# A change to a kernel

A Trainium2 kernel in raw Bass. Each change is traced through the code before it is run; then its result is given, and at the end why.

## The inputs

From the reference program:

~~~python
kernel_name = 'mk_xattn_ffn_d1_seqx_r4_8e2e26'
~~~

The reference program's inputs, by name, type and shape:

~~~text
x: float32 [4, 512, 256]
ctx_768: float32 [4, 512, 192]
L0_xattn_Wq: float32 [256, 256]
L0_xattn_bq: float32 [256]
L0_xattn_Wk: float32 [192, 256]
L0_xattn_bk: float32 [256]
L0_xattn_Wv: float32 [192, 256]
L0_xattn_bv: float32 [256]
L0_ffn_Wr: float32 [8, 256]
L0_ffn_W1: float32 [8, 1024, 256]
L0_ffn_b1: float32 [8, 1024]
L0_ffn_W2: float32 [8, 256, 1024]
L0_ffn_b2: float32 [8, 256]
~~~

## The kernel

This version passes the check below. Parts that the changes do not touch are left out, as marked.

~~~python
import math
from contextlib import ExitStack
import concourse.bass as bass
from concourse import mybir
F32 = mybir.dt.float32
F16 = mybir.dt.float16
BF16 = mybir.dt.bfloat16
I32 = mybir.dt.int32
ALU = mybir.AluOpType
ACT = mybir.ActivationFunctionType
AX = mybir.AxisListType
P = 128
B, LQ, D = 4, 512, 256
LK, TXT = 512, 192
E, M = 8, 1024
EPS = 1e-5
LEAST = -3e38
SCALE = float(D) ** -0.5
QT = LQ // P
KT = LK // P
NT = B * QT
DC = D // P
MC = M // P
TXT2 = TXT - P
FEAT = TXT + 1
PART = [P, FEAT - P]
N = NT * P
META = 4
ROW = D + META
TR = 2 * P
REGION = TR + N
UNITS = 2 * E
RING = 4
STAGE = list(range(RING + 1)) + [(u - RING - 1) % RING for u in range(RING + 1, UNITS)]
XBUF = 3
WARM2 = 5
WARM3 = 6
MQ = MC // 4
FIRST_E = E - 1
MINI = -(-((B - 2) * LQ - FIRST_E * (P - 1)) // P)
EARLY = -(-(2 * (B - 1) * LQ - MINI * P - E * (TR - 1)) // TR)
BLOCKS = (2 * N - MINI * P - EARLY * TR + E * (P - 1)) // P
SINGLES = E - 1
PAIRS = (BLOCKS - SINGLES) // 2
LATE = PAIRS + SINGLES
SLOTS = EARLY + LATE + MINI
FIRST_LATE = MINI + EARLY
TURNED = range(MINI, FIRST_LATE)
SEG = 2 * E
XB = 2
MB = 4
WARM = 14
def expert_tiles():
    pairs = list(range(EARLY + PAIRS))
    singles = list(range(EARLY + PAIRS, EARLY + LATE))
    alone = EARLY + PAIRS - SINGLES - 1
    first = list(range(EARLY + LATE, SLOTS))
    return first + pairs[:alone] + [s for both in zip(pairs[alone:-1], singles) for s in both] + pairs[-1:]
TILES = expert_tiles()
NTILES = len(TILES)
def is_pair(t):
    return TILES[t] < EARLY + PAIRS
def halves(t):
    return 2 if is_pair(t) else 1
def width(t):
    return P * halves(t)
def chunks(t):
    return MQ * 2 // halves(t)
def groups(t):
    return MC // chunks(t)
BEFORE = [sum(halves(k) for k in range(t)) for t in range(NTILES + 1)]
GROUPS = [sum(groups(k) for k in range(t)) for t in range(NTILES + 1)]
def projection_order():
    def steps(name, b, count):
        return [(name, b, k) for k in range(count)]
    values = steps("v", 0, KT)
    order = steps("a", 0, DC) + steps("qb", 0, 1) + values[0:1] + steps("xt", 0, DC)
    order += values[1:3] + steps("q", 0, DC) + values[3:4]
    for b in range(B):
        order += steps("sum", 2 * b, 1)
        if b:
            order += steps("x2t", b - 1, DC)
        if b:
            order += steps("logits", b - 1, 1)
        if b + 1 < B:
            order += steps("xt", b + 1, DC) + steps("q", b + 1, DC)
        if b:
            order += steps("rank", b - 1, 1)
        order += steps("sum", 2 * b + 1, 1)
        if b + 1 < B:
            order += steps("v", b + 1, KT)
    order += steps("x2t", B - 1, DC) + steps("logits", B - 1, 1) + steps("rank", B - 1, 1)
    return {use: n for n, use in enumerate(order)}
def taken_by_vector(use):
    return use[0] in ("rank", "sum", "qb") or use[0:2] == ("v", 0)
def build(nc, x, ctxT, WqT, bq, WkT, WvB, WrT, W1T, b1, W2T, b2, rows, out):
    uses = projection_order()
    with ExitStack() as ctx:
        def psum(name, shape, dt=F32):
            return ctx.enter_context(nc.psum_tensor(name, shape, dt))
        def sem(name):
            return ctx.enter_context(nc.semaphore(name))
        def sb(name, shape, dt=F32, scope=ctx):
            return scope.enter_context(nc.sbuf_tensor(name, shape, dt))
        w1h = sb("w1h", [P, E, DC * M], F16)
        w1l = sb("w1l", [P, E, DC * M], F16)
        w2h = sb("w2h", [P, E, MC * D], F16)
        w2l = sb("w2l", [P, E, MC * D], F16)
        ident = sb("ident", [P, P])
        before = sb("before", [P, P], BF16)
        ones = sb("ones", [P, P], BF16)
        busy = sb("busy", [P, LQ], BF16)
        ones32 = sb("ones32", [P, P])
        half = sb("half", [P, NT])
        euler = sb("euler", [P, QT])
        rank8 = sb("rank8", [P, QT, E])
        token = sb("token", [P, NT], I32)
        lane = sb("lane", [P, 2])
        spare = sb("spare", [P, 2], I32)
# ... lines 120 to 127 left out
        none = sb("none", [P, SEG])
        sq = sb("sq", [P, UNITS, 2])
        total = sb("total", [P, UNITS, 2])
        bound = sb("bound", [P, UNITS, 2])
        power = sb("power", [P, UNITS, 2], I32)
# ... lines 133 to 177 left out
        def sa(name, shape, dt=F32):
            return sb(name, shape, dt, attn)
# ... lines 180 to 201 left out
        def sm(name, shape, dt=F32):
            return sb(name, shape, dt, moe)
        g = sm("g", [P, MC, TR])
        b2_sb = sm("b2_sb", [P, E, D])
# ... lines 206 to 211 left out
        moe.close()
        proj = [psum(f"proj{i}", [P, 512]) for i in range(2)]
        s_ps = [psum(f"s_ps{i}", [P, 512]) for i in range(2)]
        t_ps = [psum(f"t_ps{i}", [P, 512]) for i in range(2)]
        o_ps = [psum(f"o_ps{i}", [P, 512]) for i in range(2)]
        h_ps = [s_ps[0], s_ps[1], t_ps[0], t_ps[1]]
        y_ps = o_ps
        wqk_in = sem("wqk_in")
        wv_in = sem("wv_in")
# ... lines 221 to 230 left out
        b1q_ready = sem("b1q_ready")
        proj_full = sem("proj_full")
        proj_free = [sem(f"proj_free{i}") for i in range(2)]
        stats1_ready = sem("stats1_ready")
        stats2_ready = sem("stats2_ready")
        ln_var = sem("ln_var")
        ln_rstd = sem("ln_rstd")
        xn_ready = sem("xn_ready")
        ln2_var = sem("ln2_var")
        ln2_rstd = sem("ln2_rstd")
        xn2_ready = sem("xn2_ready")
        s_full = sem("s_full")
        max_ready = sem("max_ready")
        p_ready = sem("p_ready")
        t_full = sem("t_full")
        pt_ready = sem("pt_ready")
        inv_ready = sem("inv_ready")
        o_full = sem("o_full")
        x2_ready = sem("x2_ready")
        gap_ready = sem("gap_ready")
        ratio_ready = sem("ratio_ready")
        row_split = sem("row_split")
        pads_set = sem("pads_set")
        chosen_ready = sem("chosen_ready")
        gate_ready = sem("gate_ready")
        sent = [sem(f"sent{i}") for i in range(2)]
        staged_in = [sem(f"staged_in{i}") for i in range(RING + 1)]
        squared = sem("squared")
        scale_ready = sem("scale_ready")
        high_ready = sem("high_ready")
        low_ready = sem("low_ready")
        chain = sem("chain")
        tables_ready = sem("tables_ready")
        spare_set = sem("spare_set")
        stored = sem("stored")
        added = sem("added")
        xt_in = [sem(f"xt_in{i}") for i in range(XB)]
        meta_in = [sem(f"meta_in{i}") for i in range(MB)]
        h_full = sem("h_full")
        g_ready = sem("g_ready")
        gs_ready = sem("gs_ready")
        y_full = sem("y_full")
        y_ready = sem("y_ready")
        g_high = sem("g_high")
        y_biased = sem("y_biased")
        gated = sem("gated")
        warmed = sem("warmed")
        def bank_of(*use):
            return proj[uses[use] % 2]
        def unit_tiles(u):
            e = u // 2
            return (w1h[:, e, :], w1l[:, e, :]) if u % 2 == 0 else (w2h[:, e, :], w2l[:, e, :])
        def rows_in(t):
            return 16 * (t // XB + 1)
        def metas_in(t):
            return 16 * (t // MB + 1)
        def split_of(t, m):
            return GROUPS[t] + m // chunks(t) + 1
        block = ctx.enter_context(nc.Block())
        @block.sync
        def _(sp):
            def load_unit(u):
                earlier = [k for k in range(u) if STAGE[k] == STAGE[u]]
                if earlier:
                    sp.wait_ge(low_ready, earlier[-1] + 1)
                src = W1T[u // 2] if u % 2 == 0 else W2T[u // 2]
                c = DC if u % 2 == 0 else MC
                sp.dma_start(stages[STAGE[u]].rearrange("p (c n) -> p c n", c=c),
                             src.rearrange("(c p) n -> p c n", p=P)).then_inc(staged_in[STAGE[u]], 16)
            def load_ctx(b):
                if b >= 2:
                    sp.wait_ge(s_full, QT * (b - 1))
                sp.dma_start(ctx_sb[b % 2][:, 0, :], ctxT[b, 0:P, :]).then_inc(ctx_in[b % 2], 16)
                sp.dma_start(ctx_sb[b % 2][0:TXT2, 1, :], ctxT[b, P:TXT, :]).then_inc(ctx_in[b % 2], 16)
            def load_x(b):
                if b >= XBUF:
                    sp.wait_ge(xn2_ready, b - XBUF + 1)
                    sp.wait_ge(stored, 16 * (b - XBUF + 1))
                sp.dma_start(x_sb[b % XBUF], x[b].rearrange("(t p) d -> p t d", p=P)).then_inc(x_in[b % XBUF], 16)
# ... lines 310 to 322 left out
            load_unit(4)
            sp.wait_ge(proj_full, uses["qb", 0, 0] + 1)
            load_x(2)
            for u in range(5, UNITS):
# ... lines 327 to 333 left out
            def load_rows(t):
                if t >= XB:
                    sp.wait_ge(h_full, GROUPS[t - XB + 1])
                if t >= MB:
                    sp.wait_ge(added, 16 * BEFORE[t - MB + 1])
                slot, wide = TILES[t], width(t)
                first = sp.value_load(row_of[0:1, slot:slot + 1], min_val=0, max_val=E * REGION - wide)
                sp.dma_start_transpose(xT[:, t % XB, :, 0:wide],
                                       rows[bass.ds(first, wide), 0:D].bitcast(F16)).then_inc(xt_in[t % XB], 16)
                sp.dma_start(xm[:, t % MB, 0:halves(t), :],
                             rows[bass.ds(first, wide), D:ROW].rearrange("(h p) d -> p h d", p=P)).then_inc(meta_in[t % MB], 16)
# ... lines 345 to 401 left out
            def rsqrt(which, b, var, done):
                pool.wait_ge(var, b + 1)
                nc.gpsimd.tensor_tensor(rstd[:, which, b * QT:(b + 1) * QT], vare[:, which, b * QT:(b + 1) * QT],
                                        half[:, b * QT:(b + 1) * QT], ALU.pow).then_inc(done, 1)
            def second_over_first(b):
                pool.wait_ge(gap_ready, b + 1)
                nc.gpsimd.tensor_tensor(ratio[:], euler[:], gap[:], ALU.pow).then_inc(ratio_ready, 1)
            def send_rows(b, k, tiles=range(QT)):
                pool.wait_ge(gate_ready, b + 1)
                pool.wait_ge(row_split, 2 * (b + 1))
                for q in tiles:
                    pool.indirect_dma_start(out=rows, out_offset=bass.IndirectOffsetOnAxis(ap=place[:, b, k, q:q + 1], axis=0),
                                            in_=send[b % 2][:, q, :], in_offset=None).then_inc(sent[b % 2], 16)
# ... lines 415 to 434 left out
            def scatter(t):
                for r in range(halves(t)):
                    pool.wait_ge(y_ready, BEFORE[t] + r + 1)
                    if r == 0:
                        pool.wait_ge(added, 16 * (BEFORE[t] + r))
                    pool.indirect_dma_start(out=out, out_offset=bass.IndirectOffsetOnAxis(
                                                ap=xm[:, t % MB, r, META - 1:META].bitcast(I32), axis=0),
                                            in_=y2[:, t % 2, r, :], in_offset=None, compute_op=ALU.add).then_inc(added, 16)
# ... lines 443 to 454 left out
        def _(pe):
            pe.wait_ge(busy_set, 1)
            for k in range(WARM):
                nc.tensor.matmul(o_ps[0][:], busy[:, 0:P], busy[:], start=True, stop=True)
            def begin(use):
                n = uses[use]
                if n >= 2:
                    pe.wait_ge(proj_free[n % 2], n // 2)
                return proj[n % 2]
            def taken(use):
                pe.wait_ge(proj_free[uses[use] % 2], uses[use] // 2 + 1)
            def fold():
                pe.wait_ge(wqk_in, 32)
                for c in range(DC):
                    bank = begin(("a", 0, c))
                    for k in range(DC):
                        i = nc.tensor.matmul(bank[:, 0:FEAT], wqT_sb[:, k, c * P:(c + 1) * P], wkT_sb[:, k, 0:FEAT],
                                             start=(k == 0), stop=(k == DC - 1))
                    i.then_inc(proj_full, 1)
                pe.wait_ge(b_in, 32)
                bank = begin(("qb", 0, 0))
                for c in range(2):
                    for k in range(DC):
                        i = nc.tensor.matmul(bank[0:PART[c], c:c + 1], wkT_sb[:, k, c * P:c * P + PART[c]], bq_sb[:, k:k + 1],
                                             start=(k == 0), stop=(k == DC - 1))
                i.then_inc(proj_full, 1)
            def values(b, chunks=range(KT)):
                pe.wait_ge(ctx_in[b % 2], 32 * (b // 2 + 1))
                for k in chunks:
                    bank = begin(("v", b, k))
                    for t in range(2):
                        i = nc.tensor.matmul(bank[:, 0:D], ctx_sb[b % 2][0:PART[t], t, k * P:(k + 1) * P],
                                             wv_sb[0:PART[t], t, :], start=(t == 0), stop=(t == 1))
                    i.then_inc(proj_full, 1)
            def turn_rows(name, b, src):
                for c in range(DC):
                    bank = begin((name, b, c))
                    for q in range(QT):
                        i = nc.tensor.transpose(bank[:, q * P:(q + 1) * P], src[:, q, c * P:(c + 1) * P], ident[:])
                    i.then_inc(proj_full, 1)
            def turn_x(b):
                pe.wait_ge(xn_ready, b + 1)
                turn_rows("xt", b, xn)
            def queries(b):
                taken(("xt", b, 0))
                taken(("xt", b, 1))
                for c in range(2):
                    bank = begin(("q", b, c))
                    for t in range(DC):
                        i = nc.tensor.matmul(bank[0:PART[c], 0:LQ], a_sb[:, t, c * P:c * P + PART[c]], normT[:, t, :],
                                             start=(t == 0), stop=(t == DC - 1))
                    i.then_inc(proj_full, 1)
            def scores(b, q):
                n = QT * b + q
                if q == 0:
                    taken(("q", b, 0))
                    taken(("q", b, 1))
                if n >= 2:
                    pe.wait_ge(p_ready, n - 1)
                for c in range(DC):
                    i = nc.tensor.matmul(s_ps[n % 2][:, 0:LK], qT[0:PART[c], c, q * P:(q + 1) * P], ctx_sb[b % 2][0:PART[c], c, :],
                                         start=(c == 0), stop=(c == DC - 1))
                i.then_inc(s_full, 1)
            def turn_probs(b, q):
                n = QT * b + q
                pe.wait_ge(p_ready, n + 1)
                if n >= 2:
                    pe.wait_ge(pt_ready, n - 1)
                for k in range(KT):
                    i = nc.tensor.transpose(t_ps[n % 2][:, k * P:(k + 1) * P], probs[:, n % 2, k * P:(k + 1) * P], ident[:])
                i.then_inc(t_full, 1)
            def attend(b, q):
                n = QT * b + q
                pe.wait_ge(pt_ready, n + 1)
                if n >= 2:
                    pe.wait_ge(x2_ready, n - 1)
                for k in range(KT):
                    i = nc.tensor.matmul(o_ps[n % 2][:, 0:D], probsT[:, n % 2, k, :], v_sb[:, k, :],
                                         start=(k == 0), stop=(k == KT - 1))
                i.then_inc(o_full, 1)
            def turn_normal(b):
                pe.wait_ge(xn2_ready, b + 1)
                turn_rows("x2t", b, xn2)
            def logits(b):
                pe.wait_ge(wr_in, 16)
                bank = begin(("logits", b, 0))
                taken(("x2t", b, 0))
                taken(("x2t", b, 1))
                for q in range(QT):
                    for c in range(DC):
                        i = nc.tensor.matmul(bank[:, q * E:(q + 1) * E], normT[:, c, q * P:(q + 1) * P],
                                             wr_sb[:, c, :], start=(c == 0), stop=(c == DC - 1))
                i.then_inc(proj_full, 1)
            def ranks(b):
                bank = begin(("rank", b, 0))
                pe.wait_ge(chosen_ready, b + 1)
                m = chosen[:].rearrange("p q e -> p (q e)")
                n = QT * E
                nc.tensor.matmul(bank[:, 0:n], before[:], m, start=True, stop=False, skip_group_check=True)
                for k in range(1, QT):
                    nc.tensor.matmul(bank[:, k * E:n], ones[:], m[:, 0:n - k * E], start=False, stop=False,
                                     skip_group_check=True)
                for k in range(QT):
                    i = nc.tensor.matmul(bank[:, n:n + E], ones[:], m[:, k * E:(k + 1) * E], start=False,
                                         stop=(k == QT - 1), skip_group_check=True)
                i.then_inc(proj_full, 1)
            def add_all(e):
                pe.wait_ge(squared, 2 * (e + 1))
                bank = begin(("sum", e, 0))
                nc.tensor.matmul(bank[:, 0:4], ones32[:], sq[:, 2 * e:2 * e + 2, :].rearrange("p u c -> p (u c)"),
                                 start=True, stop=True).then_inc(proj_full, 1)
            def keep_warm(n, bank=o_ps[0]):
                for k in range(n):
                    nc.tensor.matmul(bank[:], busy[:, 0:P], busy[:], start=True, stop=True)
            fold()
            pe.wait_ge(wv_in, 32)
            pe.wait_ge(ones_row, 2)
            values(0, range(0, 1))
            pe.wait_ge(consts, 1)
            keep_warm(WARM2)
            turn_x(0)
            values(0, range(1, 3))
            pe.wait_ge(qb_ready, 1)
            queries(0)
            values(0, range(3, KT))
            pe.wait_ge(b1q_ready, 1)
            for b in range(B):
                last = b == B - 1
                scores(b, 0)
                if not b:
                    add_all(0)
                scores(b, 1)
                if b:
                    add_all(2 * b)
                    turn_normal(b - 1)
# ... lines 590 to 595 left out
                scores(b, 3)
                if not last:
                    turn_x(b + 1)
                turn_probs(b, 2)
                attend(b, 1)
                if last:
                    ranks(b - 1)
                    add_all(2 * b + 1)
                else:
                    queries(b + 1)
                turn_probs(b, 3)
                if b and not last:
                    ranks(b - 1)
                attend(b, 2)
                if not last:
                    add_all(2 * b + 1)
                attend(b, 3)
                if not last:
                    values(b + 1)
            def hidden(t, e, piece):
                m, part = piece // 2, piece % 2
                if piece == 0:
                    pe.wait_ge(xt_in[t % XB], rows_in(t))
                group = GROUPS[t] + m // chunks(t)
                if m % chunks(t) == 0 and part == 0 and group >= 4:
                    pe.wait_ge(g_ready, group - 3)
                to = (m % chunks(t)) * width(t)
                for k in range(part * 3, part * 3 + 3):
                    w, x_at = ((w1h, 0), (w1h, DC), (w1l, 0))[k // DC]
                    c = k % DC
                    at = c * M + m * P
                    i = nc.tensor.matmul(h_ps[group % 4][:, to:to + width(t)],
                                         w[:, bass.ds(e, 1), at:at + P].rearrange("p a n -> p (a n)"),
                                         xT[:, t % XB, x_at + c, 0:width(t)],
                                         start=(k == 0), stop=(k == 3 * DC - 1))
                if m % chunks(t) == chunks(t) - 1 and part == 1:
                    i.then_inc(h_full, 1)
            def second(t, e, r, m):
                n = BEFORE[t] + r
                if m == 0 and n >= 2:
                    pe.wait_ge(y_biased, n - 1)
                if r == 0 and m % chunks(t) == 0:
# ... lines 638 to 645 left out
            def expert(t):
                slot = TILES[t]
                return pe.value_load(expert_of[0:1, slot:slot + 1], min_val=0, max_val=E - 1)
            pe.wait_ge(tables_ready, 1)
            now = expert(0)
# ... lines 651 to 653 left out
            for t in range(NTILES):
# ... lines 655 to 660 left out
                if t + 1 < NTILES:
# ... lines 662 to 667 left out
                    for piece in range(2 * MC):
                        hidden(t + 1, then, piece)
                for r in range(halves(t) if t != 1 else 0):
                    for m in range(MC):
                        second(t, now, r, m)
# ... lines 673 to 678 left out
        def _(act):
            act.dma_start(bq_sb[:], bq).then_inc(b_in, 16)
            act.dma_start(b1_sb[:], b1).then_inc(b_in, 16)
            def take(use, out_ap, in_ap, bias=None, scale=1.0):
                n = uses[use]
                if taken_by_vector(use):
                    return
                act.wait_ge(proj_full, n + 1)
                if bias is None:
                    nc.scalar.activation(out_ap, in_ap, ACT.Copy, scale=scale).then_inc(proj_free[n % 2], 1)
                else:
                    nc.scalar.activation(out_ap, in_ap, ACT.Identity, bias=bias, scale=scale).then_inc(proj_free[n % 2], 1)
            def soft(b, q):
                n = QT * b + q
                act.wait_ge(max_ready, n + 1)
                if n >= 2:
                    act.wait_ge(t_full, n - 1)
                nc.scalar.activation(probs[:, n % 2, :], s_ps[n % 2][:, 0:LK], ACT.Exp, bias=negmax[:, n:n + 1],
                                     accum_out=rowsum[:, n:n + 1]).then_inc(p_ready, 1)
            def take_turned(b, q):
                n = QT * b + q
                act.wait_ge(t_full, n + 1)
                if n >= 2:
                    act.wait_ge(o_full, n - 1)
                nc.scalar.activation(probsT[:, n % 2, :, :].rearrange("p a b -> p (a b)"), t_ps[n % 2][:],
                                     ACT.Copy).then_inc(pt_ready, 1)
            def square(u):
                act.wait_ge(staged_in[STAGE[u]], 16 * STAGE[0:u + 1].count(STAGE[u]))
                nc.scalar.activation(unit_tiles(u)[u < UNITS - 1].bitcast(BF16), stages[STAGE[u]], ACT.Square,
                                     accum_out=sq[:, u, 0:1]).then_inc(squared, 1)
            def high(u):
                act.wait_ge(scale_ready, u // 2 + 1)
                nc.scalar.activation(unit_tiles(u)[0], stages[STAGE[u]], ACT.Copy,
                                     scale=up[:, u, 0:1].bitcast(F32)).then_inc(high_ready, 1)
            def folded():
                for c in range(DC):
                    take(("a", 0, c), a_sb[:, c, 0:FEAT], bank_of("a", 0, c)[:, 0:FEAT])
            def values(b):
                for k in range(KT):
                    take(("v", b, k), v_sb[:, k, :], bank_of("v", b, k)[:, 0:D])
            def queries(b):
                for c in range(2):
                    take(("q", b, c), qT[0:PART[c], c, :], bank_of("q", b, c)[0:PART[c], 0:LQ],
                         bias=qb_sb[0:PART[c], c:c + 1], scale=SCALE)
            def turned_rows(name, b):
                for c in range(DC):
                    take((name, b, c), normT[:, c, :], bank_of(name, b, c)[:])
            def store(b):
                act.wait_ge(x2_ready, QT * (b + 1))
                if b:
                    act.wait_ge(stored, 16 * b)
                act.dma_start(out[b * LQ:(b + 1) * LQ, :].rearrange("(t p) d -> p t d", p=P),
                              x_sb[b % XBUF]).then_inc(stored, 16)
            def take_logits(b):
                take(("logits", b, 0), lg[:].rearrange("p a b -> p (a b)"), bank_of("logits", b, 0)[:, 0:QT * E])
            folded()
            act.wait_ge(consts, 1)
            turned_rows("xt", 0)
            square(0)
            act.wait_ge(qb_ready, 1)
            queries(0)
            square(1)
            for b in range(B):
                u = QT * b
                last = b == B - 1
                soft(b, 0)
                if not b:
                    high(0)
                soft(b, 1)
                if b:
                    turned_rows("x2t", b - 1)
                take_turned(b, 0)
                if last:
                    square(u + 2)
                elif b:
                    high(u)
                else:
                    high(1)
                if b:
                    take_logits(b - 1)
                soft(b, 2)
                take_turned(b, 1)
                if last:
                    act.wait_ge(xn_ready, B)
                    act.wait_ge(proj_full, uses["xt", B - 1, 1] + 1)
                    square(u + 3)
                else:
                    square(u + 2)
                if b and not last:
                    high(u + 1)
                soft(b, 3)
                if not last:
                    turned_rows("xt", b + 1)
                take_turned(b, 2)
                if not last:
                    square(u + 3)
                    queries(b + 1)
                else:
                    high(u)
                take_turned(b, 3)
                if last:
                    high(u + 1)
                    act.wait_ge(stored, 16 * (B - 1))
                else:
                    square(u + 4)
                high(u + 2)
                if not last:
                    values(b + 1)
                high(u + 3)
                store(b)
                if not last:
                    square(u + 5)
            nc.scalar.activation(warm[:, 1:2], warm[:, 0:1], ACT.Gelu).then_inc(warmed, 1)
            act.wait_ge(warmed, 1)
            act.wait_ge(tables_ready, 1)
            def gelus(t):
                slot = TILES[t]
                e = act.value_load(expert_of[0:1, slot:slot + 1], min_val=0, max_val=E - 1)
                for s in range(groups(t)):
                    group = GROUPS[t] + s
                    act.wait_ge(h_full, group + 1)
                    if t:
                        act.wait_ge(gs_ready, split_of(t - 1, (s + 1) * chunks(t) - 1))
                    for m in range(s * chunks(t), (s + 1) * chunks(t)):
                        at = (m % chunks(t)) * width(t)
                        i = nc.scalar.activation(g[:, m, 0:width(t)], h_ps[group % 4][:, at:at + width(t)], ACT.Gelu,
                                                 bias=b1_sb[:, bass.ds(e, 1), m:m + 1].rearrange("p a n -> p (a n)"),
                                                 scale=down[:, bass.ds(e * 2, 1), 0:1].rearrange("p a n -> p (a n)").bitcast(F32))
                    i.then_inc(g_ready, 1)
                    if t in TURNED:
                        act.wait_ge(g_ready, group + 1)
                        act.wait_ge(y_full, BEFORE[t - 1])
                        at = slice(s * chunks(t), (s + 1) * chunks(t))
                        nc.scalar.activation(gh[:, t % 2, at, 0:width(t)], g[:, at, 0:width(t)], ACT.Copy,
                                             scale=up[:, bass.ds(e * 2, 1), 1:2].rearrange("p a n -> p (a n)").bitcast(F32)).then_inc(g_high, 1)
            for t in range(NTILES):
                if t == MINI:
# ... lines 816 to 823 left out
        def _(dve):
            links = [0]
            def link(ins):
                links[0] += 1
                ins.then_inc(chain, 1)
                dve.wait_ge(chain, links[0])
            def set_out():
                dve.wait_ge(b_in, 32)
                dve.wait_ge(consts, 1)
                link(nc.vector.tensor_tensor(b1q[:], b1_sb[:], b1_sb[:], ALU.mult))
                link(nc.vector.tensor_scalar(b1q[:], b1q[:], 4.0, None, ALU.mult))
                nc.vector.tensor_reduce(sq[:].rearrange("p (e k) c -> p e k c", k=2)[:, :, 0, 1], b1q[:], AX.X,
                                        ALU.add).then_inc(b1q_ready, 1)
                link(nc.vector.tensor_copy(nextrow[:, 0, :], base[:]))
            def query_bias():
                n = uses["qb", 0, 0]
                dve.wait_ge(proj_full, n + 1)
                nc.vector.tensor_scalar(qb_sb[:, 0:1], proj[n % 2][:, 0:1], SCALE, None, ALU.mult).then_inc(qb_ready, 1)
                nc.vector.tensor_scalar(qb_sb[0:PART[1], 1:2], proj[n % 2][0:PART[1], 1:2], SCALE, None,
                                        ALU.mult).then_inc(proj_free[n % 2], 1)
            def first_values(chunks):
                for k in chunks:
                    n = uses["v", 0, k]
                    dve.wait_ge(proj_full, n + 1)
                    nc.vector.tensor_copy(v_sb[:, k, :], proj[n % 2][:, 0:D]).then_inc(proj_free[n % 2], 1)
            def aggregate(which, b, ready, done):
                dve.wait_ge(ready, QT * (b + 1))
                for q in range(QT):
                    i = nc.vector.bn_aggr(mv[:, which, QT * b + q, :], stats[:, which, QT * b + q, :])
                link(i)
                tiles = slice(QT * b, QT * (b + 1))
                nc.vector.tensor_scalar(vare[:, which, tiles], mv[:, which, tiles, 1], EPS, None, ALU.add).then_inc(done, 1)
            def normal(which, b, q, dst, src):
                n = QT * b + q
                return nc.vector.tensor_scalar(dst, src, mv[:, which, n, 0:1], rstd[:, which, n:n + 1],
                                               ALU.subtract, ALU.mult)
            def ln1_moments(b):
                dve.wait_ge(x_in[b % XBUF], 16 * (b // XBUF + 1))
                for q in range(QT):
                    nc.vector.bn_stats(stats[:, 0, QT * b + q, :], x_sb[b % XBUF][:, q, :]).then_inc(stats1_ready, 1)
                aggregate(0, b, stats1_ready, ln_var)
            def ln1_apply(b):
                dve.wait_ge(ln_rstd, b + 1)
                if b:
                    dve.wait_ge(proj_full, uses["xt", b - 1, 1] + 1)
                for q in range(QT):
                    i = normal(0, b, q, xn[:, q, :], x_sb[b % XBUF][:, q, :])
                i.then_inc(xn_ready, 1)
            def ln2_apply(b):
                dve.wait_ge(ln2_rstd, b + 1)
                if b:
                    dve.wait_ge(proj_full, uses["x2t", b - 1, 1] + 1)
                    dve.wait_ge(row_split, 2 * b)
                for q in range(QT):
                    i = normal(1, b, q, xn2[:, q, :], x_sb[b % XBUF][:, q, :])
                i.then_inc(xn2_ready, 1)
            def halves_of(b):
                return (send[b % 2][:, :, k * (D // 2):(k + 1) * (D // 2)].bitcast(F16) for k in range(2))
            def rows_high(b):
                dve.wait_ge(xn2_ready, b + 1)
                if b >= 2:
                    dve.wait_ge(sent[b % 2], 32 * QT * (b // 2))
                if b == 0:
                    dve.wait_ge(pads_set, 16 * E)
                    dve.wait_ge(spare_set, 16)
                high, rest = halves_of(b)
                nc.vector.tensor_copy(high, xn2[:]).then_inc(row_split, 1)
            def rows_low(b):
                dve.wait_ge(row_split, 2 * b + 1)
                high, rest = halves_of(b)
                nc.vector.tensor_tensor(rest, xn2[:], high, ALU.subtract).then_inc(row_split, 1)
            def row_max(b, q):
                n = QT * b + q
                dve.wait_ge(s_full, n + 1)
                nc.vector.tensor_reduce(negmax[:, n:n + 1], s_ps[n % 2][:, 0:LK], AX.X, ALU.max,
                                        negate=True).then_inc(max_ready, 1)
            def invert(b, q):
                n = QT * b + q
                dve.wait_ge(p_ready, n + 1)
                nc.vector.reciprocal(rowinv[:, n:n + 1], rowsum[:, n:n + 1]).then_inc(inv_ready, 1)
            def residual(b, q):
                n = QT * b + q
                dve.wait_ge(inv_ready, n + 1)
                dve.wait_ge(o_full, n + 1)
                nc.vector.scalar_tensor_tensor(out=x_sb[b % XBUF][:, q, :], in0=o_ps[n % 2][:, 0:D], scalar=rowinv[:, n:n + 1],
                                               in1=x_sb[b % XBUF][:, q, :], op0=ALU.mult, op1=ALU.add).then_inc(x2_ready, 1)
                dve.wait_ge(x2_ready, n + 1)
                nc.vector.bn_stats(stats[:, 1, n, :], x_sb[b % XBUF][:, q, :]).then_inc(stats2_ready, 1)
            def scale(e):
                n = uses["sum", e, 0]
                both = slice(2 * e, 2 * e + 2)
                sums = proj[n % 2][:, 0:4].rearrange("p (u c) -> p u c", c=2)
                dve.wait_ge(proj_full, n + 1)
                nc.vector.tensor_copy(total[:, both, :], sums).then_inc(proj_free[n % 2], 1)
                dve.wait_ge(proj_free[n % 2], n // 2 + 1)
                nc.vector.tensor_scalar(bound[:, both, 0], total[:, both, 0], 2.0, 2.0 ** -100, ALU.mult, ALU.max)
                link(nc.vector.scalar_tensor_tensor(out=bound[:, both, 1], in0=total[:, both, 0], scalar=4.0 * D,
                                                    in1=total[:, both, 1], op0=ALU.mult, op1=ALU.add))
                link(nc.vector.tensor_scalar(power[:, both, :], bound[:, both, :].bitcast(I32), 24, None, ALU.logical_shift_right))
                nc.vector.tensor_scalar(up[:, both, :], power[:, both, :], -2.0 ** 23, 205 * 2.0 ** 23, ALU.mult,
                                        ALU.add).then_inc(scale_ready, 1)
                link(nc.vector.tensor_scalar(down[:, both, :], power[:, both, :], 2.0 ** 23, 49 * 2.0 ** 23, ALU.mult, ALU.add))
            def low(u, parts=(0, 1)):
                dve.wait_ge(high_ready, u + 1)
                hi, lo = unit_tiles(u)
                for k in parts:
                    n = slice(k * M, (k + 1) * M)
                    i = nc.vector.scalar_tensor_tensor(out=lo[:, n], in0=stages[STAGE[u]][:, n], scalar=up[:, u, 0:1].bitcast(F32),
                                                       in1=hi[:, n], op0=ALU.mult, op1=ALU.subtract)
                if 1 in parts:
                    i.then_inc(low_ready, 1)
            def wide(a):
                return a.unsqueeze(2).to_broadcast([P, QT, E])
            def route_logits(b):
                n = uses["logits", b, 0]
                dve.wait_ge(proj_free[n % 2], n // 2 + 1)
                link(nc.vector.tensor_reduce(top[:], lg[:], AX.X, ALU.max))
                link(nc.vector.tensor_tensor(less_top[:], lg[:], wide(top[:]), ALU.subtract))
            def route_first(b):
                link(nc.vector.scalar_tensor_tensor(out=first_at[:], in0=less_top[:], scalar=0.0, in1=rank8[:],
                                                    op0=ALU.is_equal, op1=ALU.mult))
                link(nc.vector.tensor_reduce(first8[:], first_at[:], AX.X, ALU.max))
                link(nc.vector.tensor_tensor(first_one[:], rank8[:], wide(first8[:]), ALU.is_equal))
            def route_second(b):
                link(nc.vector.scalar_tensor_tensor(out=others[:], in0=first_one[:], scalar=LEAST,
                                                    in1=less_top[:], op0=ALU.mult, op1=ALU.add))
                nc.vector.tensor_reduce(gap[:], others[:], AX.X, ALU.max).then_inc(gap_ready, 1)
                dve.wait_ge(gap_ready, b + 1)
                link(nc.vector.tensor_tensor(second_at[:], others[:], wide(gap[:]), ALU.is_equal))
                link(nc.vector.tensor_tensor(second_at[:], second_at[:], rank8[:], ALU.mult))
                link(nc.vector.tensor_reduce(second8[:], second_at[:], AX.X, ALU.max))
                link(nc.vector.tensor_tensor(second_one[:], rank8[:], wide(second8[:]), ALU.is_equal))
                nc.vector.tensor_tensor(chosen[:], first_one[:], second_one[:], ALU.add).then_inc(chosen_ready, 1)
            def route_gates(b):
                if b >= 2:
                    dve.wait_ge(sent[b % 2], 32 * QT * (b // 2))
                if b == 0:
                    dve.wait_ge(pads_set, 16 * E)
                    dve.wait_ge(spare_set, 16)
                to = send[b % 2][:, :, D:ROW]
                nc.vector.tensor_copy(to[:, :, 2], first8[:])
                nc.vector.tensor_copy(to[:, :, 3].bitcast(I32), token[:, QT * b:QT * (b + 1)])
                dve.wait_ge(ratio_ready, b + 1)
                link(nc.vector.tensor_scalar(exp_sum[:], ratio[:], 1.0, None, ALU.add))
                link(nc.vector.reciprocal(exp_inv[:], exp_sum[:]))
                nc.vector.tensor_copy(to[:, :, 0], exp_inv[:])
                nc.vector.tensor_tensor(to[:, :, 1], ratio[:], exp_inv[:], ALU.mult)
            def route_places(b):
                n = uses["rank", b, 0]
                bank = proj[n % 2]
                dve.wait_ge(proj_full, n + 1)
                ahead = nextrow[:, b, :].unsqueeze(1).to_broadcast([P, QT, E])
                link(nc.vector.tensor_tensor(next_at[:], bank[:, 0:QT * E].rearrange("p (q e) -> p q e", e=E), ahead, ALU.add))
                nc.vector.tensor_tensor(nextrow[:, b + 1, :], bank[:, QT * E:QT * E + E], nextrow[:, b, :],
                                        ALU.add).then_inc(proj_free[n % 2], 1)
                nc.vector.tensor_tensor(place_of[:, 0], next_at[:], first_one[:], ALU.mult)
                link(nc.vector.tensor_tensor(place_of[:, 1], next_at[:], second_one[:], ALU.mult))
                link(nc.vector.tensor_reduce(place_sum[:], place_of[:], AX.X, ALU.add))
                nc.vector.tensor_copy(place[:, b, :, :], place_sum[:]).then_inc(gate_ready, 1)
            def per_slot(a, n, k):
                return a.unsqueeze(2).to_broadcast([P, n, k])
            def per_part(a, n, k):
                return a.unsqueeze(1).to_broadcast([P, n, k])
            def first_table():
                f = slice(0, FIRST_E)
                slots = slice(EARLY + LATE, SLOTS)
                n = slot_no[:, 0:MINI]
                hot, at = early_hot[:, 0:MINI, f], early_row[:, 0:MINI, f]
# ... lines 992 to 1066 left out
                nc.vector.scalar_tensor_tensor(out=late_offset[:], in0=late_pos[:], scalar=float(P), in1=late_at[:],
                                               op0=ALU.mult, op1=ALU.add)
                link(nc.vector.tensor_tensor(late_stop[:], late_stop[:], slot_wide[:], ALU.subtract))
                nc.vector.tensor_scalar(late_back[:], late_seg[:], float(E), -float(E), ALU.is_ge, ALU.mult)
                link(nc.vector.tensor_tensor(late_start[:], late_offset[:], late_stop[:], ALU.min))
                link(nc.vector.tensor_tensor(late_expert[:], late_seg[:], late_back[:], ALU.add))
                nc.vector.tensor_copy(expert_of[:, EARLY:EARLY + LATE], late_expert[:])
                nc.vector.tensor_scalar(rank_of[:, EARLY:EARLY + LATE], late_expert[:], -1.0, float(E), ALU.mult, ALU.add)
                nc.vector.tensor_tensor(again[:, EARLY:EARLY + LATE], late_offset[:], late_start[:], ALU.subtract)
                nc.vector.tensor_copy(row_of[:, EARLY:EARLY + LATE], late_start[:]).then_inc(tables_ready, 1)
            for k in range(2):
                nc.vector.memset(ctx_sb[k][TXT2:TXT2 + 1, 1, :], 1.0).then_inc(ones_row, 1)
            ln1_moments(0)
            ln1_apply(0)
            query_bias()
            first_values(range(0, 3))
            set_out()
            first_values(range(3, KT))
            for b in range(B):
                u = QT * b
                last = b == B - 1
                if b:
                    rows_high(b - 1)
                row_max(b, 0)
                if not b:
                    scale(0)
                else:
                    low(u - 1, (0,))
                row_max(b, 1)
                if b:
                    scale(2 * b)
                    low(u - 1, (1,))
                row_max(b, 2)
                if not last:
                    ln1_moments(b + 1)
                if b:
                    rows_low(b - 1)
                invert(b, 0)
                if not last:
                    ln1_apply(b + 1)
                residual(b, 0)
                row_max(b, 3)
                if b:
                    route_logits(b - 1)
                    route_first(b - 1)
                    route_second(b - 1)
                if not last:
                    low(u)
                invert(b, 1)
                residual(b, 1)
                if not last:
                    low(u + 1)
                if b:
                    route_gates(b - 1)
                    route_places(b - 1)
                if last:
                    scale(2 * b + 1)
                    low(u)
                invert(b, 2)
                residual(b, 2)
                if not last:
                    scale(2 * b + 1)
                else:
                    low(u + 1)
                invert(b, 3)
                residual(b, 3)
                if not last:
                    aggregate(1, b, stats2_ready, ln2_var)
                    low(u + 2)
                    if b == B - 2:
                        first_table()
                    ln2_apply(b)
            aggregate(1, B - 1, stats2_ready, ln2_var)
            low(UNITS - 2)
            low(UNITS - 1)
            def split(t, s, e):
                dve.wait_ge(g_ready, GROUPS[t] + s + 1)
                m, n = slice(s * chunks(t), (s + 1) * chunks(t)), slice(0, width(t))
                by = up[:, bass.ds(e * 2, 1), 1:2].rearrange("p a n -> p (a n)").bitcast(F32)
                if t not in TURNED:
                    nc.vector.tensor_scalar(gh[:, t % 2, m, n], g[:, m, n], by, None, ALU.mult).then_inc(g_high, 1)
                dve.wait_ge(g_high, GROUPS[t] + s + 1)
                nc.vector.scalar_tensor_tensor(out=gl[:, t % 2, m, n], in0=g[:, m, n], scalar=by, in1=gh[:, t % 2, m, n],
                                               op0=ALU.mult, op1=ALU.subtract).then_inc(gs_ready, 1)
            def gate(t):
                dve.wait_ge(meta_in[t % MB], metas_in(t))
                slot, n = TILES[t], slice(0, halves(t))
                rank = rank_of[:, slot:slot + 1]
                first, second, choice = (xm[:, t % MB, n, c] for c in range(3))
                nc.vector.scalar_tensor_tensor(out=gates[:, 0, n], in0=choice, scalar=rank, in1=first,
                                               op0=ALU.is_equal, op1=ALU.mult)
                link(nc.vector.scalar_tensor_tensor(out=gates[:, 1, n], in0=choice, scalar=rank, in1=second,
                                                    op0=ALU.not_equal, op1=ALU.mult))
                link(nc.vector.tensor_tensor(gates[:, 2, n], gates[:, 0, n], gates[:, 1, n], ALU.add))
                nc.vector.scalar_tensor_tensor(out=gates[:, 3, n], in0=lane[:, n], scalar=again[:, slot:slot + 1],
                                               in1=gates[:, 2, n], op0=ALU.is_ge, op1=ALU.mult).then_inc(gated, 1)
            def result(t, r, e):
                dve.wait_ge(y_full, BEFORE[t] + r + 1)
                nc.vector.scalar_tensor_tensor(out=y1[:, r, :], in0=y_ps[(BEFORE[t] + r) % 2][:, 0:D], scalar=undo[:, bass.ds(e, 1)],
                                               in1=b2_sb[:, bass.ds(e, 1), :].rearrange("p a n -> p (a n)"),
                                               op0=ALU.mult, op1=ALU.add).then_inc(y_biased, 1)
                dve.wait_ge(y_biased, BEFORE[t] + r + 1)
                nc.vector.tensor_scalar(y2[:, t % 2, r, :], y1[:, r, :], gates[:, 3, r:r + 1], None,
                                        ALU.mult).then_inc(y_ready, 1)
            def results_begin(t):
                gate(t)
                if t >= 2:
                    dve.wait_ge(added, 16 * BEFORE[t - 1])
                dve.wait_ge(gated, t + 1)
            def expert(t):
                slot = TILES[t]
                return dve.value_load(expert_of[0:1, slot:slot + 1], min_val=0, max_val=E - 1)
            dve.wait_ge(tables_ready, 1)
            before = None
# ... lines 1181 to 1220 left out
def kernel(x, ctx_768, L0_xattn_Wq, L0_xattn_bq, L0_xattn_Wk, L0_xattn_bk, L0_xattn_Wv, L0_xattn_bv,
# ... lines 1222 to 1225 left out
    def lay(a, *axes):
        a = np.asarray(a)
        return np.ascontiguousarray(a.transpose(*axes) if axes else a)
# ... lines 1229 to 1242 left out
    args = [nc.dram_tensor(n, a.shape, mybir.dt.from_np(a.dtype), kind="ExternalInput").ap() for n, a in arrays.items()]
    out = nc.dram_tensor("out", (N + TR, D), F32, kind="ExternalOutput").ap()
    rows = nc.dram_tensor("rows", (E * REGION, ROW), F32).ap()
# ... lines 1246 to 1249 left out
~~~

## The check

Each version is built for the chip and then run in the instruction-level simulator with its race detector on. The run must end, and the outputs must be finite and agree with the reference within bounds. A version can fail by a data race, a semaphore race, a deadlock, NaN or inf, wrong values, a read of memory that it has not written, or a refusal by the build. The simulator fills memory that was never written with NaN and refuses most reads of bytes that still belong to an earlier tile. The race detector takes semaphore waits and drains, with what follows from them, as order. Queue order serves between TensorE's matmuls and transposes, except in the row-tile case below; on another engine it does not order a compute instruction's write after an earlier compute instruction's read, whatever the distance. It also counts as data races, when nothing orders them, two engines on one PSUM bank and 32-partition quadrant, reads included; two matmuls from different row tiles of one tiling mode into one bank and quadrant; and two Pool instructions in which different Q7 cores both read or both write the same 16 partitions, the cores being counted from each operand's start partition. A wait on an engine's compute instruction covers its earlier compute instructions. Most reads of SBUF or PSUM bytes last written under another tensor's name are refused, padding included.

## Change 1, to the kernel above

~~~diff
--- before.py
+++ after.py
@@ -77,7 +77,6 @@
     order = steps("a", 0, DC) + steps("qb", 0, 1) + values[0:1] + steps("xt", 0, DC)
     order += values[1:3] + steps("q", 0, DC) + values[3:4]
     for b in range(B):
-        order += steps("sum", 2 * b, 1)
         if b:
             order += steps("x2t", b - 1, DC)
         if b:
@@ -86,13 +85,12 @@
             order += steps("xt", b + 1, DC) + steps("q", b + 1, DC)
         if b:
             order += steps("rank", b - 1, 1)
-        order += steps("sum", 2 * b + 1, 1)
         if b + 1 < B:
             order += steps("v", b + 1, KT)
     order += steps("x2t", B - 1, DC) + steps("logits", B - 1, 1) + steps("rank", B - 1, 1)
     return {use: n for n, use in enumerate(order)}
 def taken_by_vector(use):
-    return use[0] in ("rank", "sum", "qb") or use[0:2] == ("v", 0)
+    return use[0] in ("rank", "qb") or use[0:2] == ("v", 0)
 def build(nc, x, ctxT, WqT, bq, WkT, WvB, WrT, W1T, b1, W2T, b2, rows, out):
     uses = projection_order()
     with ExitStack() as ctx:
@@ -257,6 +255,8 @@
         staged_in = [sem(f"staged_in{i}") for i in range(RING + 1)]
         squared = sem("squared")
         scale_ready = sem("scale_ready")
+        sum_full = sem("sum_full")
+        total_ready = sem("total_ready")
         high_ready = sem("high_ready")
         low_ready = sem("low_ready")
         chain = sem("chain")
@@ -560,9 +560,10 @@
                 i.then_inc(proj_full, 1)
             def add_all(e):
                 pe.wait_ge(squared, 2 * (e + 1))
-                bank = begin(("sum", e, 0))
-                nc.tensor.matmul(bank[:, 0:4], ones32[:], sq[:, 2 * e:2 * e + 2, :].rearrange("p u c -> p (u c)"),
-                                 start=True, stop=True).then_inc(proj_full, 1)
+                if e >= 2:
+                    pe.wait_ge(total_ready, e - 1)
+                nc.tensor.matmul(o_ps[e % 2][:, D:D + 4], ones32[:], sq[:, 2 * e:2 * e + 2, :].rearrange("p u c -> p (u c)"),
+                                 start=True, stop=True).then_inc(sum_full, 1)
             def keep_warm(n, bank=o_ps[0]):
                 for k in range(n):
                     nc.tensor.matmul(bank[:], busy[:, 0:P], busy[:], start=True, stop=True)
@@ -713,8 +714,8 @@
             def folded():
                 for c in range(DC):
                     take(("a", 0, c), a_sb[:, c, 0:FEAT], bank_of("a", 0, c)[:, 0:FEAT])
-            def values(b):
-                for k in range(KT):
+            def values(b, chunks):
+                for k in chunks:
                     take(("v", b, k), v_sb[:, k, :], bank_of("v", b, k)[:, 0:D])
             def queries(b):
                 for c in range(2):
@@ -781,9 +782,11 @@
                     act.wait_ge(stored, 16 * (B - 1))
                 else:
                     square(u + 4)
+                if not last:
+                    values(b + 1, range(0, 2))
                 high(u + 2)
                 if not last:
-                    values(b + 1)
+                    values(b + 1, range(2, KT))
                 high(u + 3)
                 store(b)
                 if not last:
@@ -910,12 +913,11 @@
                 dve.wait_ge(x2_ready, n + 1)
                 nc.vector.bn_stats(stats[:, 1, n, :], x_sb[b % XBUF][:, q, :]).then_inc(stats2_ready, 1)
             def scale(e):
-                n = uses["sum", e, 0]
                 both = slice(2 * e, 2 * e + 2)
-                sums = proj[n % 2][:, 0:4].rearrange("p (u c) -> p u c", c=2)
-                dve.wait_ge(proj_full, n + 1)
-                nc.vector.tensor_copy(total[:, both, :], sums).then_inc(proj_free[n % 2], 1)
-                dve.wait_ge(proj_free[n % 2], n // 2 + 1)
+                sums = o_ps[e % 2][:, D:D + 4].rearrange("p (u c) -> p u c", c=2)
+                dve.wait_ge(sum_full, e + 1)
+                nc.vector.tensor_copy(total[:, both, :], sums).then_inc(total_ready, 1)
+                dve.wait_ge(total_ready, e + 1)
                 nc.vector.tensor_scalar(bound[:, both, 0], total[:, both, 0], 2.0, 2.0 ** -100, ALU.mult, ALU.max)
                 link(nc.vector.scalar_tensor_tensor(out=bound[:, both, 1], in0=total[:, both, 0], scalar=4.0 * D,
                                                     in1=total[:, both, 1], op0=ALU.mult, op1=ALU.add))
~~~

### Trace

1. Hunks in order.
 - `projection_order`: both "sum" steps go, so `proj` numbering, parity and the `proj_full`/`proj_free` counts shift.
 - `taken_by_vector`: "sum" goes.
 - New semaphores `sum_full` and `total_ready`.
 - `add_all`: no `begin`; waits `total_ready >= e-1` for e >= 2; writes `o_ps[e % 2][:, D:D+4]` and increments `sum_full`.
 - ACT `values` takes a chunk range; its call is split around `high(u + 2)`.
 - `scale`: reads `o_ps[e % 2][:, D:D+4]` after `sum_full`, increments and waits `total_ready`.

2. Numbering. The preamble order is a 0-1, qb 2, v 3, xt 4-5, v 6-7, q 8-9, v 10. Trip b=0 adds xt 11-12, q 13-14, v 15-18. Trip b=1 adds x2t 19-20, logits 21, xt 22-23, q 24-25, rank 26, v 27-30. The printed PE calls `turn_x`, `queries`, `ranks`, `values` follow that order; the call of `logits` stands in lines 590 to 595, left out. Each use n still waits `proj_free[n % 2] >= n // 2`, and each remaining use has one consumer (`take`, or DVE for qb, first values and rank). Nobody printed still names `uses["sum", ...]`. Consistent.

3. Operands. Columns 256 to 259 of a [128, 512] fp32 bank lie inside its 2 KiB. The matmul has M=128 and N=4, and is written before DVE copies it. DVE reads one PSUM tensor input, which is legal. A `start=True` matmul clears bits over the whole bank, but not data, per the Trainium skill's PSUM page. `add_all` sits between whole attend groups on PE, so no open accumulation loses its bits, and a later attend leaves columns 256 to 259 intact. Values are therefore not the issue; bank access order is.

4. Split of `values`. Could ACT stall for ever at `values(b+1, range(0, 2))`? In b=0 it needs `proj_full` for uses 15 and 16, issued after `attend(0, 3)`. That attend needs `pt_ready >= 4`, given by `take_turned(0, 3)`, earlier on ACT, and `x2_ready >= 2`. Use 15 needs `proj_free[1] >= 7`, with q use 13 already taken by ACT; use 16 needs use 14 taken. `add_all(1)` needs `squared >= 4`, and `square(3)` stands earlier on ACT. Then `high(2)` needs `scale_ready >= 2`, from DVE `scale(1)`, which needs `sum_full >= 2`, already issued. The `v_sb` overwrite follows a `proj_full` raised after the attends in PE order. No cycle appears.

5. e=0, bank `o_ps[0]`. Earlier writers are PE warm-ups in the same queue. DVE's `scale(0)` waits `sum_full >= 1`. Can `attend(0, 0)` write `o_ps[0]` while DVE still copies the sums? It waits `pt_ready >= 1`. On ACT, `take_turned(0, 0)` follows `high(0)`, which waits `scale_ready >= 1`, raised after `scale(0)` has copied. That chain orders the copy before the attend.

6. e=1, bank `o_ps[1]`. PE's printed tail of b=0 is `attend(0, 1)`, `queries(1)`, `turn_probs(0, 3)`, `attend(0, 2)`, `add_all(1)`, `attend(0, 3)`, `values(1)`. `attend(0, 1)` filled `o_ps[1]`, and DVE reads it in `residual(0, 1)`. Is that read ordered before `add_all(1)` writes the same bank?
 - `attend(0, 2)` waits `x2_ready >= n - 1 = 1`, which is `residual(0, 0)` only.
 - `turn_probs(0, 3)` waits `p_ready >= 4`, hence `max_ready >= 4`, which is `row_max(0, 3)`. On DVE that stands before `low(0)`, `invert(0, 1)` and `residual(0, 1)`.
 - `queries(1)` leads to ACT's taking of xt, hence `xn_ready >= 2`; `ln1_apply(1)` is also earlier on DVE.
 - `add_all(1)` waits `squared >= 4`. ACT's `square(3)` follows `take_turned(0, 2)` (`t_full >= 3`, `o_full >= 1`) and the xt copies, and itself waits only on `staged_in`. The first three unit loads of SP fall partly in left-out lines, but `load_unit(3)` takes a fresh stage and needs no earlier `low_ready`.
 - The `total_ready` wait is absent for e=1.
 The wait that covers this read, `x2_ready >= 2`, belongs to `attend(0, 3)`, after `add_all(1)`. The printed waits leave PE's write and DVE's read of one bank, in all four quadrants, unordered.

7. The other side of the same sum. `scale(1)` on DVE comes after `residual(0, 2)` and copies from `o_ps[1]`. PE issues `attend(0, 3)` directly after `add_all(1)`, into `o_ps[1][:, 0:D]`. Does any wait hold it until the copy is done? It has `pt_ready >= 4` and `x2_ready >= 2`. `pt_ready` 4 comes from `take_turned(0, 3)`, which ACT runs before `high(2)`, the first wait for `scale_ready >= 2`. `x2_ready` 2 is `residual(0, 1)`, earlier than `scale(1)` on DVE. No wait on `total_ready >= 2` occurs before `add_all(3)`. So matmul writes and the DVE copy touch one bank with nothing between them. Disjoint columns do not help: the skill's PSUM page says a collision is per bank and quadrant, not per address. In the old code the sums lay in a `proj` bank whose next PE use waited `proj_free`; that guard went with `begin`.

8. Later trips. For e=2, `square(5)` on ACT follows `store(0)`, which waits `x2_ready >= 4`, so `residual(0, 2)` is covered before `add_all(2)`. `attend(1, 0)` against the copy in `scale(2)` is less clear: on DVE `scale(2)` follows `row_max(1, 1)`, so `max_ready >= 6` does not cover it. The place of `attend(b, 0)` lies in left-out lines, so that remains open. For e=3, in b=1, `attend(1, 3)` again follows `add_all(3)` at once and waits `x2_ready >= 6` and `pt_ready >= 8`, neither after `scale(3)`: the same shape as step 7.

9. Weighing. No deadlock, illegal operand or unwritten read was found. Semaphore increments stay single-engine for the two new names. The fault met first is PE `add_all(1)` writing `o_ps[1]` against DVE `residual(0, 1)`, followed by `attend(0, 3)` against the copy in `scale(1)`. Both lack order on every schedule, and the detector counts a shared bank and quadrant between two engines as a race. The forecast is a data race on a PSUM bank.

Verdict before the run: it fails with a data race (chance of passing: 4 in 100).

### Result

The version failed with a data race.

~~~text
PsumBankConflict: PSUM bank conflict (core 0): PE WRITE(o_ps1) and the earlier DVE READ(o_ps1) both use PSUM bank 7, partitions 0-31, and nothing orders them: the earlier instruction is DVE instruction #55 and engine PE is only synchronized with DVE instructions through #51.
Prior Instruction I-10292 : DVE TensorScalarPtr wait:S[o_full]>=2 out=[dt.float32@x_own_set+256:[[1024, 128], [1, 256]]] in=[dt.float32@o_ps1_set:[[512, 128], [1, 256]], dt.float32@rowinv_set+1:[[16, 128], [1, 1]], dt.float32@x_own_set+256:[[1024, 128], [1, 256]]] op0=AluOpType.mult reverse0=False op1=AluOpType.add reverse1=False apply_transpose=False is_tensor_scalar_addr=False is_scalar_tensor_tensor=True is_tensor_tensor_scan=False negate_second_output=False  update:S[x2_ready]++1
Current Instruction I-1169 :  PE Matmult wait:S[squared]>=4 out=[dt.float32@o_ps1_set+256:[[512, 128], [1, 4]]] in=[dt.float32@sq_set+4:[[32, 128], [1, 4]], dt.float32@ones32_set:[[128, 128], [1, 128]]] start_tensor_calc=True stop_tensor_calc=True tile_size=(128, 128) tile_position=(0, 0)  update:S[sum_full]++1
~~~

## Trying a fix

Steps 6 and 7 found it: I-1169 is `add_all(1)`, waiting `squared` >= 4; I-10292, DVE #55, is `residual(0, 1)` reading `o_ps1`, while PE knows DVE only through #51. Odd sums need that residual's `x2_ready`; attends 0 and 3 need `total_ready` (steps 7, 8).

~~~diff
--- before.py
+++ after.py
@@ -529,4 +529,6 @@
                 if n >= 2:
                     pe.wait_ge(x2_ready, n - 1)
+                if q in (0, QT - 1):
+                    pe.wait_ge(total_ready, 2 * b + 1 + q // (QT - 1))
                 for k in range(KT):
                     i = nc.tensor.matmul(o_ps[n % 2][:, 0:D], probsT[:, n % 2, k, :], v_sb[:, k, :],
@@ -563,4 +565,6 @@
                 if e >= 2:
                     pe.wait_ge(total_ready, e - 1)
+                if e % 2:
+                    pe.wait_ge(x2_ready, QT * (e // 2) + 2)
                 nc.tensor.matmul(o_ps[e % 2][:, D:D + 4], ones32[:], sq[:, 2 * e:2 * e + 2, :].rearrange("p u c -> p (u c)"),
                                  start=True, stop=True).then_inc(sum_full, 1)
~~~

Odd sums now follow `residual(b, 1)`, and the attends that reuse each bank follow its copy; even sums are covered by `store`. The new risk is deadlock. `scale(2 * b + 1)` needs `attend(b, 2)` only when b is not last, and PE issues that first; for b = 3 it precedes `residual(3, 2)`. `scale(2 * b)` needs only scores 0 and 1 of its trip. Left-out calls, likely `attend(b, 0)` after `add_all`, leave a small doubt. Chance of passing: 90 in 100.

The patched version passed the check.

The run shows that the patched version ends, keeps its outputs within bounds and is free of the races the detector seeks; it was not run on a chip. The patch cures the fault and keeps the sums in `o_ps`. The waits at attends 0 and 3 rule out an overlap with a copy from the same bank, which the rule forbids. Step 5 shows `attend(0, 0)` needed no new wait; neither wait was tested alone. The forecast says `scale(2 * b)` "needs only scores 0 and 1": it also waits `sum_full`, hence `squared`. It guessed where `attend(b, 0)` stands.

## Why change 1 failed

Two engines may not use one PSUM bank and quadrant without order, disjoint columns included; the rule comes from the check and from the Trainium skill's PSUM page. Before the change, `begin` and the copy's `proj_free` increment protected the sums. The page says such a collision raises an error and mostly gives wrong reads, so a chip can return wrong results; whether the two overlap there was not run.

The trace in hindsight. The forecast was right, and step 6 decided it: it named the exact pair.

One false count, in step 6: "The first three unit loads of SP fall partly in left-out lines". Units 0 to 3, four loads, come before the printed `load_unit(4)`, and none of those calls is printed. Nothing rests on it.

Step 7's second race, `attend(0, 3)` against the copy in `scale(1)`, holds in the printed code but was not run by itself; so does its repeat for e=3 in step 8. The patched version orders both. Step 8's doubt over `attend(1, 0)` rests on left-out lines. The patched version puts a wait there, and its run does not show whether that wait was needed.

To carry over. When a small result moves into the spare columns of a PSUM bank that another stage uses, recheck order for the whole bank on each quadrant: the new write against that stage's earlier reader, and its next matmul against the new reader.
